# A change to a kernel

A Trainium2 kernel in raw Bass. Each change is traced through the code before it is run; then its result is given, and at the end why.

## The inputs

From the reference program:

~~~python
kernel_name = 'mk_macaron_d1_jaxref_r8_b32a26'
_drawn_inputs = setup_inputs
def setup_inputs(seed: int=0):
    np.random.seed(seed)
    _w = jnp.asarray
    def _L0_attn_setup():
        import jax, jax.numpy as jnp
        import numpy as np
        D_MODEL = 256
        N_HEADS = 16
        HEAD_DIM = D_MODEL // N_HEADS
        ROPE_THETA = 10000.0
        BATCH = 2
        SEQ_LEN = 256
        def _apply_rope(x):
            S = x.shape[2]
            inv_freq = 1.0 / ROPE_THETA ** (jnp.arange(0, HEAD_DIM, 2, dtype=jnp.float32) / HEAD_DIM)
            t = jnp.arange(S, dtype=jnp.float32)
            freqs = jnp.outer(t, inv_freq)
            cos = jnp.cos(freqs)
            sin = jnp.sin(freqs)
            x1 = x[..., 0::2]
            x2 = x[..., 1::2]
            rot = jnp.stack([x1 * cos - x2 * sin, x1 * sin + x2 * cos], axis=-1)
            return rot.reshape(x.shape)
        key = jax.random.key(seed)
        ks = jax.random.split(key, 5)
        scale = 1.0 / np.sqrt(D_MODEL)
        x = jax.random.normal(ks[0], (BATCH, SEQ_LEN, D_MODEL), dtype=jnp.float32)
        Wq = jax.random.normal(ks[1], (D_MODEL, D_MODEL), dtype=jnp.float32) * scale
        Wk = jax.random.normal(ks[2], (D_MODEL, D_MODEL), dtype=jnp.float32) * scale
        Wv = jax.random.normal(ks[3], (D_MODEL, D_MODEL), dtype=jnp.float32) * scale
        Wo = jax.random.normal(ks[4], (D_MODEL, D_MODEL), dtype=jnp.float32) * scale
        return {'x': x, 'Wq': Wq, 'Wk': Wk, 'Wv': Wv, 'Wo': Wo}
    _L0_attn_in = _L0_attn_setup()
    def _L0_ffn_setup():
        import jax, jax.numpy as jnp
        import numpy as np
        EPS = 1e-08
        def _bit_quant(w):
            scale = jnp.maximum(jnp.mean(jnp.abs(w)), EPS)
            w_ternary = jnp.clip(jnp.round(w / scale), -1.0, 1.0)
            return w + jax.lax.stop_gradient(w_ternary - w)
        key = jax.random.key(seed)
        k = jax.random.split(key, 5)
        emb, dff = (256, 1024)
        B, S = (4, 256)
        x = jax.random.normal(k[0], (B, S, emb), dtype=jnp.float32)
        w1 = jax.random.normal(k[1], (dff, emb), dtype=jnp.float32) * 0.02
        b1 = jax.random.normal(k[2], (dff,), dtype=jnp.float32) * 0.02
        w2 = jax.random.normal(k[3], (emb, dff), dtype=jnp.float32) * 0.02
        b2 = jax.random.normal(k[4], (emb,), dtype=jnp.float32) * 0.02
        return {'x': x, 'w1': w1, 'b1': b1, 'w2': w2, 'b2': b2}
    _L0_ffn_in = _L0_ffn_setup()
    _d = {'L0_attn_x': _L0_attn_in['x'], 'L0_attn_Wq': _L0_attn_in['Wq'], 'L0_attn_Wk': _L0_attn_in['Wk'], 'L0_attn_Wv': _L0_attn_in['Wv'], 'L0_attn_Wo': _L0_attn_in['Wo'], 'L0_ffn_w1': _L0_ffn_in['w1'], 'L0_ffn_b1': _L0_ffn_in['b1'], 'L0_ffn_w2': _L0_ffn_in['w2'], 'L0_ffn_b2': _L0_ffn_in['b2']}
    _x0 = _d['L0_attn_x']
    _d['L0_attn_x'] = jax.random.normal(jax.random.fold_in(jax.random.key(seed), 1), (16, 256, 256), dtype=_x0.dtype)
    del _x0
    return _d
def setup_inputs(seed=0):
    import zlib
    import numpy as np
    out = dict(_drawn_inputs(seed))
    spreads = {}
    factors = {'L0_attn_Wq': 8.0,
     'L0_attn_Wk': 8.0,
     'L0_attn_Wv': 8.0,
     'L0_attn_Wo': 8.0,
     'L0_ffn_b1': 8.0,
     'L0_ffn_b2': 200.0}
    for name, (base, spread) in spreads.items():
        noise = np.random.default_rng([zlib.crc32(name.encode()), seed]).standard_normal(out[name].shape)
        drawn = base * np.exp(spread * noise) if base else spread * noise
        out[name] = jnp.asarray(drawn.astype(out[name].dtype))
    for name, factor in factors.items():
        out[name] = (out[name] * factor).astype(out[name].dtype)
    return out
~~~

## The kernel

This version passes the check below. Parts that the changes do not touch are left out, as marked.

~~~python
import concourse.bass as bass
from concourse import mybir
from contextlib import ExitStack
import numpy as np
F32 = mybir.dt.float32
F32R = mybir.dt.float32r
BF16 = mybir.dt.bfloat16
ALU = mybir.AluOpType
ACT = mybir.ActivationFunctionType
AX = mybir.AxisListType
P = 128
BATCH, SEQ, D, F, HEADS = 16, 256, 256, 1024, 16
HD = D // HEADS
KC = D // P
FC = F // P
TILES = BATCH * SEQ // P
CT = 4
CHUNKS = TILES // CT
# ... lines 19 to 24 stand in the diff
PARTS = 3
SPLIT = 6 * HD
ROWS = SPLIT + PARTS
def macaron_kernel(nc, x, w1t, b1, w2t, b2, wqk, wv, wo, rope_cos, rope_sin, out):
    ctx = ExitStack()
    with ctx:
        def sb(name, shape, dt=F32):
            return ctx.enter_context(nc.sbuf_tensor(name, shape, dt))
        def bank(name):
            return ctx.enter_context(nc.psum_tensor(name, [P, 512], F32))
        def sem(name):
            return ctx.enter_context(nc.semaphore(name))
        banks = [bank(f"bank{i}") for i in range(8)]
        scratch = nc.dram_tensor("qk_parts", (BATCH, PARTS, 4, HD, 8, SEQ), BF16, kind="Internal").ap()
# ... lines 39 to 49 left out
        ident_b = sb("ident_b", [P, P], BF16)
        mask_qk = sb("mask_qk", [P, 4, P], BF16)
        mask_kq = sb("mask_kq", [P, 4, P], BF16)
# ... lines 53 to 64 left out
        thr = sb("thr", [P, 2, 2])
        w_in = [sem("w1_in"), sem("w2_in")]
        bias_in, attw_in, x_in = sem("bias_in"), sem("attw_in"), sem("x_in")
        const_ready, b2_ready = sem("const_ready"), sem("b2_ready")
        s_fold, s_tot, s_mean, s_thr, s_low, s_quant = (sem(n) for n in (
            "s_fold", "s_tot", "s_mean", "s_thr", "s_low", "s_quant"))
        s_whi, s_wlo = sem("s_whi"), sem("s_wlo")
# ... lines 72 to 78 stand in the diff
            t = slice(0, tiles)
            mean_e, mean_o = stats[:, t, 1], stats[:, t, 4]
            pool.tensor_tensor(both[:, t, :], stats[:, t, 1:3], stats[:, t, 4:6], ALU.add).then_inc(step, 1)
            pool.tensor_tensor(apart[:, t], mean_e, mean_o, ALU.subtract).then_inc(step, 1)
            pool.wait_ge(step, 5 * n + 2)
            pool.tensor_tensor(apart[:, t], apart[:, t], apart[:, t], ALU.mult).then_inc(step, 1)
            pool.tensor_scalar(variance[:, t], both[:, t, 1], 4.0 / D, 4.0 * LN_EPS, ALU.mult, ALU.add).then_inc(step, 1)
# ... lines 86 to 104 left out
        def feed_forward(phase):
            base = phase * CHUNKS
            xt_bank, h_bank, y_bank = banks[0:2], banks[2:6], banks[6:8]
            with nc.sbuf_tensor(f"g{phase}", [P, FC, CN], F32) as g, \
                    nc.sbuf_tensor(f"g_hi{phase}", [P, FC, CN], F32R) as g_hi, \
                    nc.sbuf_tensor(f"g_lo{phase}", [P, FC, CN], F32R) as g_lo, ExitStack() as staging:
                if phase == 0:
                    def st(name, shape):
                        return staging.enter_context(nc.sbuf_tensor(name, shape, F32))
# ... lines 114 to 194 left out
                def ln_apply(dve, c):
                    gc = c + base
                    dve.wait_ge(ln_rstd, 2 * gc + 2)
                    for t in range(CT):
                        nc.vector.tensor_scalar(xn[:, t, :], res[:, CT * c + t, :], mean[:, t:t + 1], rstd[:, t:t + 1],
                                                ALU.subtract, ALU.mult).then_inc(xn_ready, 1)
                def split_xt(dve, gc):
                    for k in range(KC):
                        dve.wait_ge(xt_hi_s, KC * gc + k + 1)
                        nc.vector.tensor_tensor(xt_lo[:, k, :], xt_bank[k][:], xt_hi[:, k, :].bitcast(F32), ALU.subtract)\
                          .then_inc(xt_lo_s, 1)
                @block.vector
                def _(dve):
                    if phase == 0:
# ... lines 209 to 213 left out
                        split_xt(dve, base)
                        weight_sum(1)
                        weight_round(1)
                        dve.wait_ge(s_quant, 2)
                    else:
                        ln_stats(dve, 0)
# ... lines 220 to 226 stand in the diff
                        gc = c + base
# ... lines 228 to 244 stand in the diff
                    with dve.Fori(0, CHUNKS - 1) as c:
                        chunk(c, True)
                    chunk(CHUNKS - 1, False)
                    dve.wait_ge(y_done, CT * (base + CHUNKS) + 2)
                @block.scalar
                def _(act):
                    act.preload_act_table(ACT.Gelu)
# ... lines 252 to 256 left out
                    def round_xt(gc):
                        for k in range(KC):
                            act.wait_ge(xt_ps, KC * gc + k + 1)
                            nc.scalar.copy(xt_hi[:, k, :], xt_bank[k][:]).then_inc(xt_hi_s, 1)
                    def chunk(c, more):
                        gc = c + base
# ... lines 263 to 268 stand in the diff
                    if phase == 0:
                        act.wait_ge(attw_in, 80)
                        for hi, _, full, _ in att_weights:
                            nc.scalar.copy(hi[:], full[:]).then_inc(s_whi, 1)
                        act.wait_ge(bias_in, 32)
                        act.wait_ge(s_quant, 2)
                    with act.Fori(0, CHUNKS - 1) as c:
# ... lines 276 to 278 left out
                def _(pe):
                    def transpose_x(gc):
                        pe.wait_ge(xn_ready, CT * gc + CT)
                        pe.wait_ge(xt_lo_s, KC * gc)
                        for k in range(KC):
                            for t in range(CT):
                                last = nc.tensor.transpose(xt_bank[k][:, t * P:(t + 1) * P], xn[:, t, k * P:(k + 1) * P], ident[:])
                            last.then_inc(xt_ps, 1)
                    def chunk(c, more):
                        gc = c + base
                        pe.wait_ge(xt_hi_s, KC * gc + KC)
                        pe.wait_ge(xt_lo_s, KC * gc + KC)
                        for f in range(FC):
                            pe.wait_ge(g_ready, FC * gc + f + 1)
                            for n, (k, part) in enumerate((k, part) for part in (xt_hi, xt_lo) for k in range(KC)):
# ... lines 294 to 302 stand in the diff
                                    pe.wait_ge(glo_s, FC * gc + f + 1)
                                for part in (g_hi, g_lo):
                                    last = nc.tensor.matmul(y_bank[t % 2][:, 0:D], part[:, f, t * P:(t + 1) * P], w2q[:, f, :],
                                                            start=f == 0 and part is g_hi, stop=f == FC - 1 and part is g_lo)
                            last.then_inc(y_ready, 1)
# ... lines 308 to 322 left out
        with nc.sbuf_tensor("v_all", [P, TILES, D], F32) as v_all, ExitStack() as heads:
            q6, k6 = ([heads.enter_context(nc.sbuf_tensor(f"{n}6_{p}", [ROWS, HEADS, SEQ], BF16)) for p in range(2)] for n in "qk")
            v_pad = [heads.enter_context(nc.sbuf_tensor(f"v_pad{p}", [P, QT, HEADS, 32], F32)) for p in range(2)]
            loaded = [[sem(f"att_loaded{p}{h}") for h in range(2)] for p in range(2)]
            att_const = sem("att_const")
# ... lines 328 to 335 left out
def load_heads(sp, scratch, q6, k6, loaded, at, par, half):
    heads = slice(8 * half, 8 * half + 8)
    for buf, qk, runs in ((q6, 0, Q_RUNS), (k6, 1, K_RUNS)):
        for slot, part, n in runs:
            sp.dma_start(buf[par][slot * HD:(slot + n) * HD, heads, :].rearrange("r h s -> r (h s)"),
                         scratch[at, part:part + n, 2 * qk + half].rearrange("a d h s -> (a d) (h s)")
                         if n == 1 else scratch[at, part:part + n, 2 * qk + half].rearrange("a d h s -> a d (h s)"))\
              .then_inc(loaded[par][half], 16)
def project(nc, sem, banks, scratch, res, v_all, wqk_hi, wqk_lo, wv_hi, wv_lo, cos_t, sin_t, ident, ident_b,
            stats, normaliser, mean, rstd, xn, xt_hi, xt_lo, q6, k6, v_pad, loaded, att_const):
    (stat_s, mom_s, rstd_s, xn_s, xt_ps, hi_s, lo_s, qk_ready, v_ready, rope_s, rot_s, top_s,
     rest_s, mid_s, low_s, parts_ps, parts_sb, last_sb, stored, v_done) = (sem("qkv_" + n) for n in (
        "stat", "mom", "rstd", "xn", "xt_ps", "hi", "lo", "qk_ready", "v_ready", "rope", "rot", "top",
        "rest", "mid", "low", "parts_ps", "parts_sb", "last_sb", "stored", "v_done"))
    xt_bank, qk_bank, v_bank, part_bank = banks[0], banks[1:3], banks[3:5], banks[5:8]
# ... lines 351 to 361 left out
    with nc.sbuf_tensor("by_cos", [P, QT, 2 * D], F32) as by_cos, nc.sbuf_tensor("by_sin", [P, QT, 2 * D], F32) as by_sin, \
            nc.sbuf_tensor("rot", [P, QT, 2 * D], F32) as rot, nc.sbuf_tensor("rest", [P, QT, 2 * D], F32) as rest, \
            nc.sbuf_tensor("parts", [P, QT, PARTS, 2 * D], BF16) as parts, \
            nc.sbuf_tensor("parts_t", [P, PARTS, 4, SEQ], BF16) as parts_t, nc.Block() as block:
# ... lines 366 to 368 left out
        def _(dve):
# ... lines 370 to 384 left out
            def rotate(b):
                for t in range(QT):
# ... lines 387 to 392 left out
                    for e in range(2):
                        last = nc.vector.tensor_tensor(s[:, :, :, e, :], q[:, :, :, 1 - e, :],
                                                       sin_t[:, t, e, :].unsqueeze(1).unsqueeze(3).broadcast_to([P, 4, HD // 2, 8]),
                                                       ALU.mult)
# ... lines 397 to 403 stand in the diff
            def body(b, par, pair):
                if known(b, 1, BATCH):
                    take_rest(b - 1)
                if known(b, 0, BATCH - 2):
                    low_xt(b + 1, 1 - par)
# ... lines 409 to 453 left out
        def _(act):
            def round_xt(b, par):
                act.wait_ge(xt_ps, b + 1)
                nc.scalar.copy(xt[par][0], xt_view).then_inc(hi_s, 1)
            def middle(b):
                for t in range(QT):
                    act.wait_ge(rest_s, QT * b + t + 1)
# ... lines 461 to 469 stand in the diff
                if known(b, 1, BATCH):
                    middle(b - 1)
                for t in range(QT):
                    act.wait_ge(v_ready, QT * b + t + 1)
                    nc.scalar.copy(v_all[:, QT * b + t, :], v_bank[t][:, 0:D]).then_inc(v_done, 1)
                if known(b, 1, BATCH):
# ... lines 476 to 484 left out
        def _(pe):
            def transpose_x(b, par):
                pe.wait_ge(xn_s, CT * ((b - par) // 2) + CT if isinstance(b, int) else 2 * (b - par) + CT)
                if known(b, 1, BATCH):
                    pe.wait_ge(lo_s, b)
                for k in range(KC):
                    for t in range(QT):
                        last = nc.tensor.transpose(xt_bank[:, k * SEQ + t * P:k * SEQ + (t + 1) * P],
                                                   xn[:, QT * par + t, k * P:(k + 1) * P], ident[:])
                last.then_inc(xt_ps, 1)
            def transpose_parts(b):
# ... lines 496 to 502 stand in the diff
                            last = nc.tensor.transpose(view[:, a, t * P:(t + 1) * P], parts[:, t, j, a * P:(a + 1) * P], ident_b[:])
                    last.then_inc(parts_ps, 1)
            passes = [(k, a, w) for a, w in ((0, 0), (0, 1), (1, 0)) for k in range(KC)]
            def body(b, par, pair):
                if known(b, 0, BATCH - 2):
                    transpose_x(b + 1, 1 - par)
                pe.wait_ge(hi_s, b + 1)
                pe.wait_ge(lo_s, b + 1)
                for t in range(QT):
                    for o, w_hi, w_lo, ready, used in ((qk_bank[t][:], wqk_hi, wqk_lo, qk_ready, rope_s),
# ... lines 513 to 515 left out
                        for n, (k, a, w) in enumerate(passes):
                            last = nc.tensor.matmul(o, xt[par][a][:, k, t * P:(t + 1) * P], (w_hi, w_lo)[w][:, k, :],
                                                    start=n == 0, stop=n == len(passes) - 1)
                        last.then_inc(ready, 1)
                if known(b, 1, BATCH):
                    transpose_parts(b - 1)
            transpose_x(0, 0)
            steady(pe, body)
            transpose_parts(BATCH - 1)
# ... lines 525 to 552 stand in the diff
        probs = [sb(f"probs{p}", [P, 4 * SEQ + 4 * P]) for p in range(2)]
        o_sb = [sb(f"o_sb{p}", [P, SEQ]) for p in range(2)]
# ... lines 555 to 665 stand in the diff
            def ANT(b):
                dve.wait_ge(att_hi_s, b.at + 1)
                nc.vector.tensor_tensor(att_lo[:].rearrange("p k s -> p (k s)"), out_bank[:],
                                        att_hi[:].rearrange("p k s -> p (k s)").bitcast(F32), ALU.subtract).then_inc(att_lo_s, 1)
            def WO(b):
# ... lines 671 to 762 stand in the diff
                    pe.wait_ge(vp_ready, b.at + 1)
                if b.second or g >= 2:
                    pe.wait_ge(o_copied, GROUPS * b.at + g - 1)
                for j in range(4):
                    nc.tensor.matmul(o_bank[g % 2][32 * j:32 * j + 32, 0:SEQ], v_pad[b.par][:, 0, 4 * g + j, :],
                                     probs[g % 2][:, j * SEQ:(j + 1) * SEQ], start=True, stop=False, skip_group_check=True)
                for j in range(4):
                    last = nc.tensor.matmul(o_bank[g % 2][32 * j:32 * j + 32, P:SEQ], v_pad[b.par][:, 1, 4 * g + j, :],
                                            probs[g % 2][:, 4 * SEQ + j * P:4 * SEQ + (j + 1) * P], start=False, stop=True,
                                            skip_group_check=True)
                last.then_inc(pv_done, 1)
            def OT(b, g):
                pe.wait_ge(o_copied, GROUPS * b.at + g + 1)
# ... lines 776 to 789 stand in the diff
                last.then_inc(mt_ps, 1)
            def ANT(b):
                pe.wait_ge(normed, GROUPS * b.at + GROUPS)
                if b.second:
                    pe.wait_ge(wo_done, b.at)
                for k in range(KC):
                    for t in range(QT):
                        last = nc.tensor.transpose(out_bank[:, k * SEQ + t * P:k * SEQ + (t + 1) * P],
                                                   att[:, t, k * P:(k + 1) * P], ident[:])
                last.then_inc(att_ps, 1)
            def WO(b):
                pe.wait_ge(att_lo_s, b.at + 1)
                passes = [(k, a, w) for a, w in ((att_hi, wo_hi), (att_hi, wo_lo), (att_lo, wo_hi)) for k in range(KC)]
                for t in range(QT):
                    for n, (k, a, w) in enumerate(passes):
# ... lines 805 to 812 stand in the diff
    def __add__(self, n):
        return Batch(self.at + n, (self.par + n) % 2)
    def __sub__(self, n):
        return Batch(self.at - n, (self.par - n) % 2)
    @property
    def known(self):
        return isinstance(self.at, int)
    @property
    def turn(self):
        return self.at // 2 + 1 if self.known else (self.at - self.par) // 2 + 1
# ... lines 823 to 831 stand in the diff
    def before(self):
        return (self.at + 1) // 2 if self.known else (self.at + self.par) // 2
def kernel(**inputs):
# ... lines 835 to 860 left out
~~~

## The check

Each version is built for the chip and then run in the instruction-level simulator with its race detector on. The run must end, and the outputs must be finite and agree with the reference within bounds. A version can fail by a data race, a semaphore race, a deadlock, NaN or inf, wrong values, a read of memory that it has not written, or a refusal by the build. The simulator fills memory that was never written with NaN and refuses most reads of bytes that still belong to an earlier tile.

## Change 1, to the kernel above

~~~diff
--- before.py
+++ after.py
@@ -19,6 +19,8 @@
 CN = CT * P
 QT = SEQ // P
 GROUPS = HEADS // 4
+BY_ACT = (0, 2, 4)
+BY_DVE = (1, 3, 5, 6, 7)
 LN_EPS = 1e-5
 QUANT_EPS = 1e-8
 MASKED = -1e30
@@ -72,7 +74,7 @@
         ln_stat, ln_mom, ln_rstd, xn_ready = (sem(n) for n in (
             "ln_stat", "ln_mom", "ln_rstd", "xn_ready"))
         xt_ps, xt_hi_s, xt_lo_s = sem("xt_ps"), sem("xt_hi_s"), sem("xt_lo_s")
-        h_ready, g_ready, ghi_s, glo_s = sem("h_ready"), sem("g_ready"), sem("ghi_s"), sem("glo_s")
+        h_ready, g_ready, ghi_s, ghi_act, glo_s = sem("h_ready"), sem("g_ready"), sem("ghi_s"), sem("ghi_act"), sem("glo_s")
         y_ready, y_done, xb_ready = sem("y_ready"), sem("y_done"), sem("xb_ready")
         out_s = sem("out_s")
         def normaliser(pool, step, done, n, tiles):
@@ -220,7 +222,10 @@
                         ln_apply(dve, 0)
                         split_xt(dve, base)
                     def low_part(gc, f):
-                        dve.wait_ge(ghi_s, FC * gc + f + 1)
+                        if f in BY_ACT:
+                            dve.wait_ge(ghi_act, len(BY_ACT) * gc + BY_ACT.index(f) + 1)
+                        else:
+                            dve.wait_ge(ghi_s, len(BY_DVE) * gc + BY_DVE.index(f) + 1)
                         nc.vector.tensor_tensor(g_lo[:, f, :], g[:, f, :], g_hi[:, f, :].bitcast(F32), ALU.subtract)\
                           .then_inc(glo_s, 1)
                     def chunk(c, more):
@@ -228,17 +233,18 @@
                         if more:
                             ln_stats(dve, c + 1)
                         for f in range(FC):
-                            dve.wait_ge(g_ready, 4 + FC * gc + f + 1)
-                            nc.vector.tensor_copy(g_hi[:, f, :], g[:, f, :]).then_inc(ghi_s, 1)
+                            if f in BY_DVE:
+                                dve.wait_ge(g_ready, 4 + FC * gc + f + 1)
+                                nc.vector.tensor_copy(g_hi[:, f, :], g[:, f, :]).then_inc(ghi_s, 1)
                             if f > 0:
                                 low_part(gc, f - 1)
-                            if f == 1 and more:
-                                ln_apply(dve, c + 1)
                         low_part(gc, FC - 1)
                         if more:
-                            split_xt(dve, gc + 1)
+                            ln_apply(dve, c + 1)
                         dve.wait_ge(xb_ready, gc + 1)
                         for t in range(CT):
+                            if t == 2 and more:
+                                split_xt(dve, gc + 1)
                             dve.wait_ge(y_ready, CT * gc + t + 1)
                             nc.vector.scalar_tensor_tensor(res[:, CT * c + t, :], y_bank[t % 2][:, 0:D], 0.5,
                                                            res[:, CT * c + t, :], ALU.mult, ALU.add).then_inc(y_done, 1)
@@ -263,6 +269,9 @@
                         for f in range(FC):
                             act.wait_ge(h_ready, FC * gc + f + 1)
                             nc.scalar.activation(g[:, f, :], h_bank[f % 4][:], ACT.Gelu, bias=b1c[:, f:f + 1]).then_inc(g_ready, 1)
+                            if f - 1 in BY_ACT:
+                                act.wait_ge(g_ready, 4 + FC * gc + f)
+                                nc.scalar.copy(g_hi[:, f - 1, :], g[:, f - 1, :]).then_inc(ghi_act, 1)
                         if more:
                             round_xt(gc + 1)
                     round_xt(base)
@@ -294,9 +303,9 @@
                                 last = nc.tensor.matmul(h_bank[f % 4][:], w1q[:, k, f * P:(f + 1) * P], part[:, k, :],
                                                         start=n == 0, stop=n == 2 * KC - 1)
                             last.then_inc(h_ready, 1)
-                        if more:
-                            transpose_x(gc + 1)
                         for t in range(CT):
+                            if t == 2 and more:
+                                transpose_x(gc + 1)
                             pe.wait_ge(y_done, CT * gc + t + 1)
                             for f in range(FC):
                                 if t == 0:
@@ -397,7 +406,7 @@
                     last.then_inc(rope_s, 1)
             def evacuate(b):
                 dve.wait_ge(stored, 16 * b)
-                for j in range(2):
+                for j in range(1):
                     dve.wait_ge(parts_ps, PARTS * b + j + 1)
                     nc.vector.tensor_copy(parts_t[:, j, :, :].rearrange("p a s -> p (a s)"), part_bank[j][:].bitcast(BF16))\
                       .then_inc(parts_sb, 1)
@@ -461,9 +470,10 @@
                     nc.scalar.copy(parts[:, t, 1, :], rest[:, t, :]).then_inc(mid_s, 1)
             def evacuate(b):
                 act.wait_ge(stored, 16 * b)
-                act.wait_ge(parts_ps, PARTS * b + 3)
-                nc.scalar.copy(parts_t[:, 2, :, :].rearrange("p a s -> p (a s)"), part_bank[2][:].bitcast(BF16))\
-                  .then_inc(last_sb, 1)
+                for j in range(1, PARTS):
+                    act.wait_ge(parts_ps, PARTS * b + j + 1)
+                    nc.scalar.copy(parts_t[:, j, :, :].rearrange("p a s -> p (a s)"), part_bank[j][:].bitcast(BF16))\
+                      .then_inc(last_sb, 1)
             def body(b, par, pair):
                 if known(b, 0, BATCH - 2):
                     round_xt(b + 1, 1 - par)
@@ -496,7 +506,7 @@
                 for j in range(PARTS):
                     pe.wait_ge((top_s, mid_s, low_s)[j], QT * b + QT)
                     if known(b, 1, BATCH):
-                        pe.wait_ge(*((parts_sb, 2 * b) if j < 2 else (last_sb, b)))
+                        pe.wait_ge(*((parts_sb, b) if j == 0 else (last_sb, 2 * b - 2 + j)))
                     view = part_bank[j][:].bitcast(BF16).rearrange("p (a s) -> p a s", a=4)
                     for t in range(QT):
                         for a in range(4):
@@ -525,28 +535,29 @@
         @block.sync
         def _(sp):
             def store(b):
-                sp.wait_ge(last_sb, b + 1)
-                sp.wait_ge(parts_sb, 2 * b + 2)
+                sp.wait_ge(parts_sb, b + 1)
+                sp.wait_ge(last_sb, 2 * b + 2)
                 sp.dma_start(scratch[b].rearrange("j a d h s -> (d h) (j a) s"),
                              parts_t[:].rearrange("p j a s -> p (j a) s")).then_inc(stored, 16)
             store(0)
             store(1)
             sp.wait_ge(stored, 32)
-            for p in range(2):
-                for half in range(2):
-                    load_heads(sp, scratch, q6, k6, loaded, p, p, half)
-            with sp.Fori(2, BATCH) as b:
+            for n in range(4):
+                load_heads(sp, scratch, q6, k6, loaded, n // 2, n // 2, n % 2)
+                store(2 + n)
+            with sp.Fori(6, BATCH) as b:
                 store(b)
             sp.wait_ge(stored, 16 * BATCH)
 def attend(nc, sem, banks, scratch, res, v_all, wo_hi, wo_lo, ident, ident_b, mask_qk, mask_kq, q6, k6, v_pad, loaded,
            att_const):
     U = 3 * GROUPS
-    ring, o_bank, turn_bank, out_bank = banks[0:4], banks[4:6], banks[6], banks[7]
+    HALF = HEADS // 2
+    s_ring, t_ring, o_bank, turn_bank, out_bank = banks[0:2], banks[2:4], banks[4:6], banks[6], banks[7]
     (s_ready, s_done, max_s, t_ready, t_done, pv_done, o_copied, turned, normed, att_ps, att_hi_s, att_lo_s,
      wo_ready, wo_done, mt_ps, mt_sb, vp_ready, den_s, zeroed) = (sem("att_" + n) for n in (
         "s_ready", "s_done", "max", "t_ready", "t_done", "pv_done", "o_copied", "turned", "normed", "att_ps", "att_hi",
         "att_lo", "wo_ready", "wo_done", "mt_ps", "mt_sb", "vp_ready", "den", "zeroed"))
-    m_loaded = [sem(f"att_m_loaded{p}") for p in range(2)]
+    m_loaded = [[sem(f"att_m_loaded{p}{h}") for h in range(2)] for p in range(2)]
     with ExitStack() as ctx:
         def sb(name, shape, dt=F32):
             return ctx.enter_context(nc.sbuf_tensor(name, shape, dt))
@@ -555,111 +566,122 @@
         rden = sb("rden", [P, QT, 4])
         att = sb("att", [P, QT, D])
         att_hi, att_lo = sb("att_hi_t", [P, KC, SEQ], F32R), sb("att_lo_t", [P, KC, SEQ], F32R)
-        mx = sb("mx", [P, QT, HEADS])
-        neg, neg_rest = sb("neg", [P, QT, HEADS]), sb("neg_rest", [P, QT, HEADS])
-        m_parts = sb("m_parts", [P, QT, P // HEADS, HEADS], BF16)
-        mt = sb("mt", [PARTS * HEADS, SEQ], BF16)
+        mx = sb("mx", [P, 2, QT, HALF])
+        neg, neg_rest = sb("neg", [P, QT, HALF]), sb("neg_rest", [P, QT, HALF])
+        m_parts = sb("m_parts", [P, QT, P // HALF, HALF], BF16)
+        zero = sb("zero", [P, QT, HALF])
+        mt = [sb(f"mt{h}", [PARTS * HALF, SEQ], BF16) for h in range(2)]
         block = ctx.enter_context(nc.Block())
-        def schedule(S, T, MT, PV, OT, ANT, WO, MAX, loop):
-            def scores(b, out_of):
-                S(b, 0)
-                if out_of is not None:
-                    OT(out_of, 3)
-                S(b, 1)
-                if out_of is not None:
-                    ANT(out_of)
-                S(b, 2)
-                S(b, 3)
-                if out_of is not None:
-                    WO(out_of)
-                MAX(b)
-            def mix(b, more):
-                T(b, 0)
-                T(b, 1)
-                PV(b, 0)
-                if more:
-                    MT(b + 1)
-                T(b, 2)
-                PV(b, 1)
-                OT(b, 0)
-                T(b, 3)
-                PV(b, 2)
-                OT(b, 1)
-                PV(b, 3)
-                OT(b, 2)
-            scores(Batch(0, 0), None)
-            MT(Batch(0, 0))
-            scores(Batch(1, 1), None)
-            mix(Batch(0, 0), True)
+        def schedule(S, T, MAX, MT, PV, OT, ANT, WO, loop):
+            def group(b, g):
+                for u in range(3):
+                    if not b.last:
+                        S(b + 1, g, u)
+                    T(b, g, u)
+                    if u == 1 and g == 2 and not b.last:
+                        MT(b + 1, 0)
+                    if u == 1 and g == 0:
+                        MT(b, 1)
+                if not b.last and g % 2 == 1:
+                    MAX(b + 1, g // 2)
+                if g > 0:
+                    PV(b, g - 1)
+                elif b.second:
+                    PV(b - 1, GROUPS - 1)
+                if b.second and g == 2:
+                    ANT(b - 1)
+                if g > 1:
+                    OT(b, g - 2)
+                elif b.second:
+                    OT(b - 1, g + 2)
+                if b.second and g == 3:
+                    WO(b - 1)
+            first = Batch(0, 0)
+            for g in range(GROUPS):
+                for u in range(3):
+                    S(first, g, u)
+                if g % 2 == 1:
+                    MAX(first, g // 2)
+            MT(first, 0)
+            for g in range(GROUPS):
+                group(first, g)
             with loop(0, (BATCH - 4) // 2) as i:
                 for k in range(2):
-                    b = Batch(2 * i + 1 + k, (1 + k) % 2)
-                    scores(b + 1, b - 1)
-                    mix(b, True)
-            for n in range(BATCH - 3, BATCH - 1):
-                b = Batch(n, n % 2)
-                scores(b + 1, b - 1)
-                mix(b, True)
-            b = Batch(BATCH - 1, 1)
-            OT(b - 1, 3)
-            ANT(b - 1)
-            WO(b - 1)
-            mix(b, False)
-            OT(b, 3)
-            ANT(b)
-            WO(b)
+                    for g in range(GROUPS):
+                        group(Batch(2 * i + 1 + k, (1 + k) % 2), g)
+            for n in range(BATCH - 3, BATCH):
+                for g in range(GROUPS):
+                    group(Batch(n, n % 2), g)
+            end = Batch(BATCH - 1, (BATCH - 1) % 2)
+            PV(end, 3)
+            OT(end, 2)
+            OT(end, 3)
+            ANT(end)
+            WO(end)
         def nothing(*_):
             pass
         @block.sync
         def _(sp):
-            def T(b, g):
-                if g % 2 == 1 and b.refill:
+            def T(b, g, u):
+                if u == 2 and g % 2 == 1 and b.refill:
                     sp.wait_ge(t_ready, U * b.at + 3 * g + 3)
                     load_heads(sp, scratch, q6, k6, loaded, b.at + 2, b.par, g // 2)
-            def MT(b):
-                sp.wait_ge(mt_sb, b.at + 1)
+            def MT(b, half):
+                sp.wait_ge(mt_sb, 2 * b.at + half + 1)
                 for j in range(PARTS):
-                    sp.dma_start(q6[b.par][SPLIT + j:SPLIT + j + 1, :, :], mt[j * HEADS:(j + 1) * HEADS, :]).then_inc(m_loaded[b.par], 16)
-            schedule(nothing, T, MT, nothing, nothing, nothing, nothing, nothing, sp.Fori)
+                    sp.dma_start(q6[b.par][SPLIT + j:SPLIT + j + 1, HALF * half:HALF * half + HALF, :],
+                                 mt[half][j * HALF:(j + 1) * HALF, :]).then_inc(m_loaded[b.par][half], 16)
+            schedule(nothing, T, nothing, MT, nothing, nothing, nothing, nothing, sp.Fori)
         @block.gpsimd
         def _(pool):
             def pad(b):
                 pool.tensor_copy(v_pad[b.par][:, :, :, 0:HD],
                                  v_all[:, bass.ts(b.at, QT), :].rearrange("p t (h e) -> p t h e", e=HD)).then_inc(vp_ready, 1)
+            def MAX(b, half):
+                n = 5 * (2 * b.at + half)
+                pool.wait_ge(s_done, U * b.at + 6 * half + 6)
+                pool.tensor_tensor(neg[:], zero[:], mx[:, half, :, :], ALU.subtract).then_inc(max_s, 1)
+                if b.second or half:
+                    pool.wait_ge(mt_ps, 2 * b.at + half)
+                pool.tensor_tensor(m_parts[:, :, 0, :], zero[:], mx[:, half, :, :], ALU.subtract).then_inc(max_s, 1)
+                pool.wait_ge(max_s, n + 2)
+                pool.tensor_tensor(neg_rest[:], neg[:], m_parts[:, :, 0, :], ALU.subtract).then_inc(max_s, 1)
+                pool.wait_ge(max_s, n + 3)
+                pool.tensor_tensor(m_parts[:, :, 1, :], neg_rest[:], zero[:], ALU.add).then_inc(max_s, 1)
+                pool.wait_ge(max_s, n + 4)
+                pool.tensor_tensor(m_parts[:, :, 2, :], neg_rest[:], m_parts[:, :, 1, :], ALU.subtract).then_inc(max_s, 1)
+            def PV(b, g):
+                if g == GROUPS - 1 and b.refill:
+                    pool.wait_ge(pv_done, GROUPS * b.at + GROUPS)
+                    pad(b + 2)
+            pool.memset(m_parts[:], 0.0).then_inc(zeroed, 1)
+            pool.wait_ge(zeroed, 1)
+            pool.memset(zero[:], 0.0).then_inc(zeroed, 1)
+            pool.wait_ge(zeroed, 2)
             for p in range(2):
                 pad(Batch(p, p))
-            with pool.Fori(0, (BATCH - 2) // 2) as i:
-                for p in range(2):
-                    pool.wait_ge(pv_done, GROUPS * (2 * i + p) + GROUPS)
-                    pad(Batch(2 * i + 2 + p, p))
+            schedule(nothing, nothing, MAX, nothing, PV, nothing, nothing, nothing, pool.Fori)
         @block.vector
         def _(dve):
-            def S(b, g):
-                for u in range(3):
-                    dve.wait_ge(s_ready, U * b.at + 3 * g + u + 1)
-                    r = ring[(3 * g + u) % 4][:]
-                    if u == 0:
-                        o, i = mx[:, 0, 4 * g:4 * g + 4], r.rearrange("p (h k) -> p h k", h=4)
-                    else:
-                        o, i = mx[:, 1, 4 * g + 2 * u - 2:4 * g + 2 * u], r.rearrange("p (h k) -> p h k", h=2)
-                    nc.vector.tensor_reduce(o, i, AX.X, ALU.max).then_inc(s_done, 1)
-            def MAX(b):
-                n = 5 * b.at
-                dve.wait_ge(s_done, U * b.at + U)
-                nc.vector.tensor_scalar(neg[:], mx[:], -1.0, None, ALU.mult).then_inc(max_s, 1)
-                dve.wait_ge(max_s, n + 1)
-                nc.vector.tensor_copy(m_parts[:, :, 0, :], neg[:]).then_inc(max_s, 1)
-                dve.wait_ge(max_s, n + 2)
-                nc.vector.tensor_tensor(neg_rest[:], neg[:], m_parts[:, :, 0, :], ALU.subtract).then_inc(max_s, 1)
-                dve.wait_ge(max_s, n + 3)
-                nc.vector.tensor_copy(m_parts[:, :, 1, :], neg_rest[:]).then_inc(max_s, 1)
-                dve.wait_ge(max_s, n + 4)
-                nc.vector.tensor_tensor(m_parts[:, :, 2, :], neg_rest[:], m_parts[:, :, 1, :], ALU.subtract).then_inc(max_s, 1)
+            def S(b, g, u):
+                dve.wait_ge(s_ready, U * b.at + 3 * g + u + 1)
+                if g % 2 == 0 and u == 0 and (b.second or g):
+                    if b.second:
+                        dve.wait_ge(max_s, 10 * (b.at - 1) + 5 * (g // 2) + 2)
+                r = s_ring[(3 * g + u) % 2][:]
+                h = 4 * (g % 2)
+                if u == 0:
+                    o, i = mx[:, g // 2, 0, h:h + 4], r.rearrange("p (h k) -> p h k", h=4)
+                else:
+                    o, i = mx[:, g // 2, 1, h + 2 * u - 2:h + 2 * u], r.rearrange("p (h k) -> p h k", h=2)
+                nc.vector.tensor_reduce(o, i, AX.X, ALU.max).then_inc(s_done, 1)
             def OT(b, g):
                 dve.wait_ge(turned, GROUPS * b.at + g + 1)
                 o = turn_bank[:, 0:QT * P].rearrange("p (t j e) -> p t j e", t=QT, j=4)
                 nc.vector.reciprocal(rden[:], o[:, :, :, HD]).then_inc(den_s, 1)
                 dve.wait_ge(den_s, GROUPS * b.at + g + 1)
+                if g == 0 and b.second:
+                    dve.wait_ge(att_ps, b.at)
                 nc.vector.tensor_tensor(att[:, :, 4 * HD * g:4 * HD * (g + 1)].rearrange("p t (j e) -> p t j e", j=4),
                                         o[:, :, :, 0:HD], rden[:].unsqueeze(3).broadcast_to([P, QT, 4, HD]), ALU.mult)\
                   .then_inc(normed, 1)
@@ -671,92 +693,79 @@
                 dve.wait_ge(wo_ready, b.at + 1)
                 nc.vector.tensor_tensor(res[:, bass.ts(b.at, QT), :], out_bank[:].rearrange("p (t d) -> p t d", t=QT),
                                         res[:, bass.ts(b.at, QT), :], ALU.add).then_inc(wo_done, 1)
-            nc.vector.memset(m_parts[:], 0.0).then_inc(zeroed, 1)
-            dve.wait_ge(zeroed, 1)
-            schedule(S, nothing, nothing, nothing, OT, ANT, WO, MAX, dve.Fori)
+            schedule(S, nothing, nothing, nothing, nothing, OT, ANT, WO, dve.Fori)
             dve.wait_ge(wo_done, BATCH)
         @block.scalar
         def _(act):
-            def T(b, g):
-                if b.second or g >= 2:
+            def T(b, g, u):
+                if u == 0 and (b.second or g >= 2):
                     act.wait_ge(pv_done, GROUPS * b.at + g - 1)
-                for u in range(3):
-                    act.wait_ge(t_ready, U * b.at + 3 * g + u + 1)
-                    nc.scalar.activation(probs[g % 2][:, 512 * u:512 * u + 512], ring[(3 * g + u) % 4][:], ACT.Exp, scale=0.25)\
-                      .then_inc(t_done, 1)
+                act.wait_ge(t_ready, U * b.at + 3 * g + u + 1)
+                nc.scalar.activation(probs[g % 2][:, 512 * u:512 * u + 512], t_ring[(3 * g + u) % 2][:], ACT.Exp, scale=0.25)\
+                  .then_inc(t_done, 1)
             def PV(b, g):
                 act.wait_ge(pv_done, GROUPS * b.at + g + 1)
                 if b.second or g >= 2:
                     act.wait_ge(turned, GROUPS * b.at + g - 1)
                 nc.scalar.copy(o_sb[g % 2][:], o_bank[g % 2][:, 0:SEQ]).then_inc(o_copied, 1)
-            def MT(b):
-                act.wait_ge(mt_ps, b.at + 1)
-                if b.refilled:
-                    act.wait_ge(m_loaded[1 - b.par], 48 * b.before)
-                nc.scalar.copy(mt[:], turn_bank[0:PARTS * HEADS, 0:SEQ // 2].bitcast(BF16)).then_inc(mt_sb, 1)
+            def MT(b, half):
+                act.wait_ge(mt_ps, 2 * b.at + half + 1)
+                if b.second:
+                    act.wait_ge(m_loaded[1 - b.par][half], 48 * b.before)
+                nc.scalar.copy(mt[half][:], turn_bank[0:PARTS * HALF, 0:SEQ // 2].bitcast(BF16)).then_inc(mt_sb, 1)
             def ANT(b):
                 act.wait_ge(att_ps, b.at + 1)
                 nc.scalar.copy(att_hi[:].rearrange("p k s -> p (k s)"), out_bank[:]).then_inc(att_hi_s, 1)
-            schedule(nothing, T, MT, PV, nothing, ANT, nothing, nothing, act.Fori)
+            act.preload_act_table(ACT.Exp)
+            schedule(nothing, T, nothing, MT, PV, nothing, ANT, nothing, act.Fori)
         @block.tensor
         def _(pe):
-            def S(b, g):
-                if g % 2 == 0:
+            def S(b, g, u):
+                n = 3 * g + u
+                if g % 2 == 0 and u == 0:
                     pe.wait_ge(loaded[b.par][g // 2], LOADS * b.turn)
-                for u in range(3):
-                    n = 3 * g + u
-                    if n >= 4:
-                        pe.wait_ge(s_done, U * b.at + n - 3)
-                    elif b.second_s:
-                        pe.wait_ge(t_done, U * (b.at - 2) + U - 3 + n)
-                    elif b.first_s:
-                        pe.wait_ge(s_done, U * b.at - 3 + n)
-                    r = ring[n % 4]
-                    if u == 0:
-                        nc.tensor.matmul(r[:], ident_b[:], mask_qk[:].rearrange("p a k -> p (a k)"), start=True, stop=False,
-                                         skip_group_check=True)
-                        for j in range(4):
-                            h = 4 * g + j
-                            last = nc.tensor.matmul(r[:, j * P:(j + 1) * P], q6[b.par][0:SPLIT, h, 0:P], k6[b.par][0:SPLIT, h, 0:P],
-                                                    start=False, stop=j == 3, skip_group_check=True)
-                    else:
-                        nc.tensor.matmul(r[:].rearrange("p (a k) -> p a k", a=2)[:, :, P:SEQ], ident_b[:], mask_qk[:, 0:2, :],
-                                         start=True, stop=False, skip_group_check=True)
-                        for j in range(2):
-                            h = 4 * g + 2 * u - 2 + j
-                            last = nc.tensor.matmul(r[:, j * SEQ:(j + 1) * SEQ], q6[b.par][0:SPLIT, h, P:SEQ], k6[b.par][0:SPLIT, h, :],
-                                                    start=False, stop=j == 1, skip_group_check=True)
-                    last.then_inc(s_ready, 1)
-            def T(b, g):
-                if g == 0:
-                    pe.wait_ge(m_loaded[b.par], 48 * b.turn)
-                for u in range(3):
-                    n = 3 * g + u
-                    if n >= 4:
-                        pe.wait_ge(t_done, U * b.at + n - 3)
-                    else:
-                        if b.last:
-                            pe.wait_ge(t_done, U * b.at - 3 + n)
-                            if n == 0:
-                                pe.wait_ge(s_done, U * BATCH)
-                        else:
-                            pe.wait_ge(s_done, U * (b.at + 1) + U - 3 + n)
-                    r = ring[n % 4]
-                    if u < 2:
-                        nc.tensor.matmul(r[:].rearrange("p (a q) -> p a q", a=2)[:, :, 0:P], ident_b[:], mask_kq[:, 0:2, :],
-                                         start=True, stop=False, skip_group_check=True)
-                        for j in range(2):
-                            h = 4 * g + 2 * u + j
-                            last = nc.tensor.matmul(r[:, j * SEQ:(j + 1) * SEQ], k6[b.par][0:ROWS, h, 0:P], q6[b.par][0:ROWS, h, :],
-                                                    start=False, stop=j == 1, skip_group_check=True)
-                    else:
-                        nc.tensor.matmul(r[:], ident_b[:], mask_kq[:].rearrange("p a k -> p (a k)"), start=True, stop=False,
-                                         skip_group_check=True)
-                        for j in range(4):
-                            h = 4 * g + j
-                            last = nc.tensor.matmul(r[:, j * P:(j + 1) * P], k6[b.par][0:ROWS, h, P:SEQ], q6[b.par][0:ROWS, h, P:SEQ],
-                                                    start=False, stop=j == 3, skip_group_check=True)
-                    last.then_inc(t_ready, 1)
+                if b.second or n >= 2:
+                    pe.wait_ge(s_done, U * b.at + n - 1)
+                r = s_ring[n % 2]
+                q, k = q6[b.par], k6[b.par]
+                if u == 0:
+                    nc.tensor.matmul(r[:], ident_b[:], mask_qk[:].rearrange("p a k -> p (a k)"), start=True, stop=False,
+                                     skip_group_check=True)
+                    for j in range(4):
+                        h = 4 * g + j
+                        last = nc.tensor.matmul(r[:, j * P:(j + 1) * P], q[0:SPLIT, h, 0:P], k[0:SPLIT, h, 0:P],
+                                                start=False, stop=j == 3, skip_group_check=True)
+                else:
+                    nc.tensor.matmul(r[:].rearrange("p (a k) -> p a k", a=2)[:, :, P:SEQ], ident_b[:], mask_qk[:, 0:2, :],
+                                     start=True, stop=False, skip_group_check=True)
+                    for j in range(2):
+                        h = 4 * g + 2 * u - 2 + j
+                        last = nc.tensor.matmul(r[:, j * SEQ:(j + 1) * SEQ], q[0:SPLIT, h, P:SEQ], k[0:SPLIT, h, :],
+                                                start=False, stop=j == 1, skip_group_check=True)
+                last.then_inc(s_ready, 1)
+            def T(b, g, u):
+                n = 3 * g + u
+                if g % 2 == 0 and u == 0:
+                    pe.wait_ge(m_loaded[b.par][g // 2], 48 * b.turn)
+                if b.second or n >= 2:
+                    pe.wait_ge(t_done, U * b.at + n - 1)
+                r = t_ring[n % 2]
+                q, k = q6[b.par], k6[b.par]
+                if u < 2:
+                    nc.tensor.matmul(r[:].rearrange("p (a q) -> p a q", a=2)[:, :, 0:P], ident_b[:], mask_kq[:, 0:2, :],
+                                     start=True, stop=False, skip_group_check=True)
+                    for j in range(2):
+                        h = 4 * g + 2 * u + j
+                        last = nc.tensor.matmul(r[:, j * SEQ:(j + 1) * SEQ], k[0:ROWS, h, 0:P], q[0:ROWS, h, :],
+                                                start=False, stop=j == 1, skip_group_check=True)
+                else:
+                    nc.tensor.matmul(r[:], ident_b[:], mask_kq[:].rearrange("p a k -> p (a k)"), start=True, stop=False,
+                                     skip_group_check=True)
+                    for j in range(4):
+                        h = 4 * g + j
+                        last = nc.tensor.matmul(r[:, j * P:(j + 1) * P], k[0:ROWS, h, P:SEQ], q[0:ROWS, h, P:SEQ],
+                                                start=False, stop=j == 3, skip_group_check=True)
+                last.then_inc(t_ready, 1)
             def PV(b, g):
                 pe.wait_ge(t_done, U * b.at + 3 * g + 3)
                 if g == 0:
@@ -776,14 +785,18 @@
                 if b.second or g >= 1:
                     pe.wait_ge(normed, GROUPS * b.at + g)
                 if g == 0 and not b.last:
-                    pe.wait_ge(mt_sb, b.at + 2)
+                    pe.wait_ge(mt_sb, 2 * b.at + 3)
+                if g == 2 and not b.last:
+                    pe.wait_ge(mt_sb, 2 * b.at + 4)
                 for t in range(QT):
                     last = nc.tensor.transpose(turn_bank[:, t * P:(t + 1) * P], o_sb[g % 2][:, t * P:(t + 1) * P], ident[:])
                 last.then_inc(turned, 1)
-            def MT(b):
-                pe.wait_ge(max_s, 5 * b.at + 5)
-                if b.refilled:
-                    pe.wait_ge(normed, GROUPS * (b.at - 1))
+            def MT(b, half):
+                pe.wait_ge(max_s, 10 * b.at + 5 * half + 5)
+                if b.second:
+                    pe.wait_ge(normed, GROUPS * (b.at - 1) + 2 * half)
+                elif half:
+                    pe.wait_ge(mt_sb, 1)
                 for t in range(QT):
                     last = nc.tensor.transpose(turn_bank[:, t * P // 2:(t + 1) * P // 2].bitcast(BF16),
                                                m_parts[:, t, :, :].rearrange("p a h -> p (a h)"), ident_b[:])
@@ -805,8 +818,7 @@
                         last = nc.tensor.matmul(out_bank[:, t * D:(t + 1) * D], a[:, k, t * P:(t + 1) * P], w[:, k, :],
                                                 start=n == 0, stop=n == len(passes) - 1)
                 last.then_inc(wo_ready, 1)
-            pe.wait_ge(att_const, 6)
-            schedule(S, T, MT, PV, OT, ANT, WO, nothing, pe.Fori)
+            schedule(S, T, nothing, MT, PV, OT, ANT, WO, pe.Fori)
 class Batch:
     def __init__(self, at, par):
         self.at, self.par = at, par
@@ -823,9 +835,6 @@
     @property
     def second(self):
         return not self.known or self.at >= 1
-    second_s = property(lambda self: not self.known or self.at >= 2)
-    first_s = property(lambda self: self.known and self.at == 1)
-    refilled = second
     refill = property(lambda self: not self.known or self.at < BATCH - 2)
     last = property(lambda self: self.known and self.at == BATCH - 1)
     @property
~~~

### Trace

1. Inventory of the hunks, in order.
 - Constants `BY_ACT` (0,2,4) and `BY_DVE` (1,3,5,6,7); new semaphore `ghi_act`.
 - FFN DVE: `low_part` waits are split, three `g_hi` copies leave, `ln_apply` and `split_xt` move later.
 - FFN ACT: three `g_hi` copies. FFN PE: `transpose_x(gc+1)` moves between y tiles 1 and 2.
 - Projection: `part_bank[1]` moves from DVE to ACT; `parts_sb` counts 1 and `last_sb` 2 per batch; the SP loads interleave with stores 2..5.
 - Attention: banks 0-1 are `s_ring` and 2-3 are `t_ring`. `mx`, `neg`, `m_parts`, `mt` and `m_loaded` go by halves, with a new `zero`. MAX runs on gpsimd, the schedule is new, and the PE `att_const` wait is removed.

2. FFN counts. ACT at f=1,3,5 copies g_hi 0,2,4 after `g_ready >= 4+FC*gc+f`, which is the activation of f-1 (the offset 4 is also in DVE's own wait). `ghi_act` is 3gc+1..3; DVE waits `3*gc+index+1`. `ghi_s` is 5gc+1..5, with f=1,3,5,6,7 at indices 0..4. All match.

3. Can ACT overwrite `g_hi` while chunk gc-1 still reads it? At f=1 ACT has passed `h_ready >= 8gc+2`. PE issued those h matmuls after every y matmul of gc-1, and the Trainium skill's TensorE page states that MATMULs complete in program order. DVE's reads in `low_part` are behind `glo_s`, which PE awaited for those y matmuls. Ordered.

4. Moved transpose. PE: y0, y1, `transpose_x(gc+1)`, y2, y3. It needs xn_ready, which `ln_apply` gives before DVE waits for any y, and xt_lo_s KC*(gc+1), already met. DVE does y0, y1, then `split_xt`, needing ACT's `round_xt`, which needs xt_ps. PE's t=2 wait, 4gc+3, is met by DVE's t=0 given the initial two that the final `+ 2` shows. No cycle. The ACT write to `xt_hi` follows all h matmuls of gc through xt_ps. `xn` is rewritten only after `split_xt(gc)`, hence after its transposes.

5. Projection. Evacuation: DVE j=0 waits 3b+1; ACT j=1,2 wait 3b+2, 3b+3. PE reuse: bank 0 waits parts_sb b; j=1 waits last_sb 2b-1; j=2 waits 2b. Batch b-1 gives 2b-1 and 2b. The store waits b+1 and 2b+2. `stored >= 16*b` before either evacuation leaves one store in flight. Loads n=0..3 give (0,0),(0,1),(1,0),(1,1) after stored 32; stores 2..5, then the loop from 6, cover all 16.

6. S and T rings. S at n waits s_done 12b+n-1, the reduction of unit n-2; 12 is even, so parity carries across batches. T waits t_done likewise. DVE and ACT now serve separate banks.

7. MAX on gpsimd. All operands are SBUF, legal there. MAX(b,h) waits s_done 12b+6h+6, exactly the units of groups 2h and 2h+1. `neg` is rewritten after the previous op 3, since op 4 waited for it. `neg_rest` is rewritten after wait n+2, which includes the previous op 5. `m_parts` waits mt_ps 2b+h, the previous MT. DVE refills `mx` half h of batch b after max_s 10(b-1)+5h+2, both reads of the earlier MAX. `zero` and the padding are waited by zeroed 1 and 2.

8. First trips: can MAX(0,1) block? It needs mt_ps 1 from MT(0,0), which PE reaches after S(0,3,2); the DVE reductions of batch 0 take no max_s wait. MT(0,0) needs max_s 5, from MAX(0,0), issued earlier. MT(0,1) in group(0,0) needs max_s 10 and mt_sb 1. These proceed.

9. `turn_bank`. PE uses run: MT(b,1), OT(b-1,2), OT(b-1,3), MT(b+1,0), OT(b,0), OT(b,1). MT(b,1) waits normed 4(b-1)+2, OT(b-1,1). OT(b-1,2) waits mt_sb 2(b-1)+4 = 2b+2. MT(b+1,0) waits normed 4b. OT(b,0) waits mt_sb 2b+3. Each previous reader is named.
 Exception: MT(1,0) in group(0,2) follows MT(0,1) with only normed >= 0. Is ACT's copy done? T(0,2,0) precedes it on PE and waits `m_loaded[0][1] >= 48`, whose DMAs waited mt_sb 2. That wait orders the overwrite.

10. Loads. `mt[h]` reuse waits m_loaded[1-par][h] 48*before: b=1 gives 48 on parity 0, b=2 gives 48 on parity 1, b=15 gives 8*48 on parity 0. SP's refill of half 0 comes at T(b,1,2) after t_ready 12b+6, before S(b+2,0,0) in group(b+1,0); half 1 comes in group(b,3), before S(b+2,2,0). Row ranges 0:96 and 96:99 are disjoint. Transposed rows are a*8+h, 24 in all, matching the slices of `mt`.

11. Outputs. T(b,g,0) on ACT needs pv_done 4b+g-1, PV(b,g-2), issued one group earlier. ACT's PV(b,g-1) needs turned 4b+g-2, OT(b,g-3), also earlier. `att` at g=0 waits att_ps b, and PE's ANT(b-1) precedes OT(b,0). WO(b-1) in group(b,3) waits att_lo_s, so both readers of `out_bank` are done. The next ANT waits wo_done.

12. Middle and last. Loop i=0..5 gives b=1..12, then 13, 14, 15. Pads are 0, 1 at first, then b+1 in group(b,0) up to 15: sixteen. At b=15 no S, MAX or MT(16) runs. The tail PV3, OT2, OT3, ANT, WO completes the counts; OT3's rewrite of `rden` is behind `turned`, itself behind normed of OT2.

13. Removed `pe.wait_ge(att_const, 6)`. The increments are in left-out lines, since attend's printed bodies contain none. `v_pad` also has vp_ready, but the constant rows of `k6` have no wait of their own left. Pool reads `v_all` in attend without a v_done wait even in the passing version, so some other ordering from projection into attend exists. The lines that write the `k6` constants are left out here.

14. Weighing. The counts close at the first, middle and last trips, and space growth is tiny. The riskiest new access is MT(1,0) overwriting `turn_bank`, closed by `pe.wait_ge(m_loaded[b.par][g // 2], 48 * b.turn)`. The remaining doubt is the removed constant wait, a possible race. The forecast is a pass.

Verdict before the run: it passes the check (chance of passing: 82 in 100).

### Result

The version passed the check.

## Why change 1 passed

A near version failed with a data race:

~~~text
RaceCondition: Single-core race (core 0)
WRITE(att) without proper synchronization with prior op READ(att) which is PE instruction #1933, but this WRITE is only synchronized with PE instructions through #1932.
Prior Instruction I-3849 :  PE Matmult wait:S[att_wo_done]>=R[PE_tmp_3618] out=[dt.float32@bank7_set:[[512, 128], [1, 128]]] in=[dt.float32@ident_set:[[128, 128], [1, 128]], dt.float32@att_set:[[512, 128], [1, 128]]] start_tensor_calc=True stop_tensor_calc=True is_transpose=True tile_size=(128, 128) tile_position=(0, 0) 
[cut]
~~~

From that version to this one:

~~~diff
--- before.py
+++ after.py
@@ -589,10 +589,10 @@
                 elif b.second:
                     PV(b - 1, GROUPS - 1)
+                if b.second and g == 2:
+                    ANT(b - 1)
                 if g > 1:
                     OT(b, g - 2)
                 elif b.second:
                     OT(b - 1, g + 2)
-                if b.second and g == 2:
-                    ANT(b - 1)
                 if b.second and g == 3:
                     WO(b - 1)
@@ -681,4 +681,6 @@
                 nc.vector.reciprocal(rden[:], o[:, :, :, HD]).then_inc(den_s, 1)
                 dve.wait_ge(den_s, GROUPS * b.at + g + 1)
+                if g == 0 and b.second:
+                    dve.wait_ge(att_ps, b.at)
                 nc.vector.tensor_tensor(att[:, :, 4 * HD * g:4 * HD * (g + 1)].rearrange("p t (j e) -> p t j e", j=4),
                                         o[:, :, :, 0:HD], rden[:].unsqueeze(3).broadcast_to([P, QT, 4, HD]), ALU.mult)\
~~~

The tightest place is `att`, a single buffer shared by consecutive batches. PE's `ANT(b-1)` transposes read all of it. DVE's `OT(b, 0)` writes columns 0 to 63 for batch b in the same `group(b, 2)`.

The near version issued `OT(b, 0)` before `ANT(b-1)`. DVE's write waited for `turned` 4b+1, which PE raised before the `ANT(b-1)` reads. PE needed only `normed` 4b, already met by `OT(b-1, 3)`, and `wo_done`. Neither side waited for the other. The message fits: the read is PE #1933, a transpose of `att_set` into bank7 that waits on `att_wo_done`, and the write is synchronized only through #1932. The write is likely the `att` multiply of `OT(b, 0)`, with #1932 the last transpose of PE's `OT(b, 0)`; the message names neither.

The passing version issues `ANT(b-1)` first and adds `dve.wait_ge(att_ps, b.at)` at g=0. `ANT(b-1)` raises `att_ps` to b on its last transpose, and TensorE matmuls complete in program order by the Trainium skill's TensorE page, so all reads precede the write. Groups 1 to 3 follow on DVE's queue. There is no cycle: `ANT(b-1)` needs `normed` 4b, from `OT(b-1, 3)` in `group(b, 1)`.

The deciding rule, from code and message: a write to a reused buffer whose last reader is on another engine needs a wait, or a barrier, that covers that reader.

On a chip. No chip run of this version is shown, and a pass in the simulator leaves that open.

The trace in hindsight. The forecast was right. Step 11 decided it: it names both protections of `att`, the wait for `att_ps` b and PE's `ANT(b-1)` ahead of `OT(b, 0)`. Step 14 ranked the `turn_bank` overwrite by `MT(1, 0)` as riskier; its closing line holds, since `T(0, 2, 0)` waits for 48 on `m_loaded[0][1]`, whose DMAs waited for `mt_sb` 2. Step 13 rested on left-out lines: the pass settles in the simulator that removing `pe.wait_ge(att_const, 6)` leaves no race there, though not which line orders the constant rows of `k6`. The initial four increments of `g_ready` and two of `y_done` in steps 2 and 4 also stand in left-out lines.

To carry over. When a software pipeline is reordered so that one batch's stages overlap the next batch's, check for each single-buffered tile that each write waits for a signal raised after the last read of the data it overwrites.
